# A change to a kernel

A Trainium2 kernel in raw Bass. Each change is traced through the code before it is run; then its result is given, and at the end why.

## The reference

~~~python
import numpy as np
import jax
import jax.numpy as jnp
def _softmax(x, axis=-1):
    return jax.nn.softmax(x, axis=axis)
def _gelu(x):
    return jax.nn.gelu(x, approximate=True)
def _silu(x):
    return jax.nn.silu(x)
def _sigmoid(x):
    return jax.nn.sigmoid(x)
def _layernorm(x, axis=-1, eps=1e-05):
    m = jnp.mean(x, axis=axis, keepdims=True)
    v = jnp.var(x, axis=axis, keepdims=True)
    return (x - m) / jnp.sqrt(v + eps)
def _scatter_add(tgt, idx, src, axis=0):
    return tgt.at[idx].add(src)
def _segment_sum(src, seg, n):
    return jax.ops.segment_sum(src, seg, n)
kernel_name = 'mk_adj_preln_d1_adj_r2_e39c36'
def setup_inputs(seed: int=0):
    np.random.seed(seed)
    _w = jnp.asarray
    def _rec_inputs():
        import jax
        import jax.numpy as jnp
        _gk = jax.random.key(seed)
        x = -0.0005207 + 1.001 * jax.random.normal(jax.random.fold_in(_gk, 1), (4096, 128), jnp.float32)
        _w = (1.0 + jnp.arange(4096, dtype=jnp.float32)) ** (-0.5)
        _w = _w / _w.mean()
        _pij = jnp.clip(0.00390625 * _w[:, None] * _w[None, :], 0.0, 1.0)
        _a = jax.random.uniform(jax.random.fold_in(_gk, 2), (4096, 4096)) < _pij
        adj = _a.astype(jnp.int32)
        return (x, adj)
    x, adj = _rec_inputs()
    def _L0_gnn_setup():
        import jax, jax.numpy as jnp
        import numpy as np
        ALPHA = 0.2
        NEG_INF = -9000000000000000.0
        key = jax.random.key(seed)
        k1, k2, k3, k4 = jax.random.split(key, 4)
        N, F_in, F_out = (4096, 128, 128)
        x = jax.random.normal(k1, (N, F_in), dtype=jnp.float32)
        adj = jax.random.randint(k2, (N, N), 0, 2, dtype=jnp.int32)
        W = jax.random.normal(k3, (F_in, F_out), dtype=jnp.float32) * (1.0 / np.sqrt(F_in))
        a = jax.random.normal(k4, (2 * F_out, 1), dtype=jnp.float32) * 0.05
        return {'x': x, 'adj': adj, 'W': W, 'a': a}
    _L0_gnn_all = _L0_gnn_setup()
    _L0_gnn_in = {k: v for k, v in _L0_gnn_all.items() if k in ('W', 'a')}
    del _L0_gnn_all
    return {'x': x, 'adj': adj, 'L0_gnn_W': _L0_gnn_in['W'], 'L0_gnn_a': _L0_gnn_in['a']}
def reference(x, adj, L0_gnn_W, L0_gnn_a):
    import jax
    import jax.numpy as jnp
    def _L0_gnn_ref(x, adj, W, a):
        import jax, jax.numpy as jnp
        import numpy as np
        ALPHA = 0.2
        NEG_INF = -9000000000000000.0
        h = x @ W
        F_out = h.shape[1]
        a1 = a[:F_out, 0]
        a2 = a[F_out:, 0]
        s1 = h @ a1
        s2 = h @ a2
        e = jax.nn.leaky_relu(s1[:, None] + s2[None, :], negative_slope=ALPHA)
        scores = jnp.where(adj > 0, e, NEG_INF)
        attention = jax.nn.softmax(scores, axis=1)
        h_prime = attention @ h
        return jax.nn.elu(h_prime)
    h = jnp.maximum(_layernorm(x, axis=-1), 0.0)
    x = x + _L0_gnn_ref(h, adj, L0_gnn_W, L0_gnn_a)
    return x
_drawn_inputs = setup_inputs
def setup_inputs(seed=0):
    import zlib
    import numpy as np
    out = dict(_drawn_inputs(seed))
    spreads = {}
    factors = {}
    for name, (base, spread) in spreads.items():
        noise = np.random.default_rng([zlib.crc32(name.encode()), seed]).standard_normal(out[name].shape)
        drawn = base * np.exp(spread * noise) if base else spread * noise
        out[name] = jnp.asarray(drawn.astype(out[name].dtype))
    for name, factor in factors.items():
        out[name] = (out[name] * factor).astype(out[name].dtype)
    return out
~~~

## The kernel

This version passes the check below. Parts that the changes do not touch are left out, as marked.

~~~python
import concourse.bass as bass
from concourse import mybir
from contextlib import ExitStack
def gat_kernel(nc: bass.Bass, x: bass.AP, adj: bass.AP, adjT: bass.AP, W: bass.AP, wT: bass.AP, a: bass.AP,
               out: bass.AP):
    import math
    fp32 = mybir.dt.float32
    fp16 = mybir.dt.float16
    bf16 = mybir.dt.bfloat16
    i32 = mybir.dt.int32
    ALU = mybir.AluOpType
    ACT = mybir.ActivationFunctionType
    AX = mybir.AxisListType
    P = 128
    N, F = x.shape
    T = N // P
    GT = 4
    G = T // GT
    GC = GT * P
    CT = 8
    C = T // CT
    ST = 8
# ... lines 23 to 35 stand in the diff
    LIFT = 2.0 ** 96
    LOGTOP = 12 * math.log(2.0)
# ... lines 38 to 43 stand in the diff
    x_v = x.rearrange("(p t) f -> p t f", p=P)
    out_v = out.rearrange("(p t) f -> p t f", p=P)
    adj_v = adj.rearrange("(p t) n -> t p n", p=P)
    ctx = ExitStack()
    with ctx:
        def sb(name, shape, dt=fp32):
            return ctx.enter_context(nc.sbuf_tensor(name, shape, dt))
# ... lines 51 to 61 stand in the diff
        rstd = sb("rstd", [P, T])
        shift = sb("shift", [P, T])
        ysum = sb("ysum", [P, G + 1])
        square = sb("square", [P, P])
        hsum = sb("hsum", [P, D])
        rest = sb("rest", [P, D])
# ... lines 68 to 84 stand in the diff
        gs = sb("gs", [P, T, 2 * D], fp16)
# ... lines 86 to 105 stand in the diff
        g_res = late[:, GC + 2 * F:GC + 3 * F]
# ... lines 107 to 113 stand in the diff
        adj_in = [sem(f"adj_in{k}") for k in range(R)]
        out_done = sem("out_done")
# ... lines 116 to 153 stand in the diff
        gf_ready = sem("gf_ready")
        g_hi = sem("g_hi")
        g_ready = sem("g_ready")
        mask_ready = sem("mask_ready")
        w_ready = sem("w_ready")
        w_used = sem("w_used")
# ... lines 160 to 169 stand in the diff
        gen_adj = sem("gen_adj")
        gen_step = sem("gen_step")
# ... lines 172 to 175 left out
        gen_num = sem("gen_num")
        gen_min = sem("gen_min")
# ... lines 178 to 183 stand in the diff
            return eng.value_load(flag[0:1, 0:1], min_val=0, max_val=1)
        @block.sync
        def _(sp):
            for c in range(C):
                sp.dma_start(xs[:, c * CT:(c + 1) * CT, :], x_v[:, c * CT:(c + 1) * CT, :]).then_inc(x_in[c], 16)
            for k in range(R):
                sp.dma_start(ring[:, k, :], adjT[k]).then_inc(adj_in[k], 16)
            general = chosen(sp)
            with sp.If(general == 0):
                with sp.Fori(1, S * Q // R) as r:
                    for k in range(R):
# ... lines 195 to 201 stand in the diff
            with sp.If(general == 1):
                for k in range(R):
                    sp.wait_ge(adj_in[k], 16)
                sp.wait_ge(mask_ready, 2)
                sp.dma_start(row_adj, adj_v[0]).then_inc(gen_adj, 16)
                with sp.Fori(1, T) as t:
                    sp.wait_ge(gen_scores, t)
                    sp.dma_start(row_adj, adj_v[t]).then_inc(gen_adj, 16)
        @block.gpsimd
        def _(pool):
            nc.gpsimd.memset(ident[:, :], 0.0).then_inc(ident_zero, 1)
# ... lines 213 to 254 stand in the diff
                step(nc.gpsimd.tensor_tensor(rest[:, :], rest[:, :], hsum_part[:, 1, :], ALU.subtract))
                step(nc.gpsimd.tensor_copy(hsum_part[:, 2, :], rest[:, :]))
                for k in range(3):
# ... lines 258 to 266 stand in the diff
                    pool.dma_start(out_v[:, bass.ds(t, 1), :], g_res.unsqueeze(1)).then_inc(gen_out, 16)
                pool.wait_ge(gen_out, 16 * T)
        @block.tensor
        def _(pe):
            def turn(g):
                pe.wait_ge(xn_pool, g + 1)
                pe.wait_ge(xn_dve, g + 1)
                if g >= 2:
                    pe.wait_ge(yT_ready, g - 1)
# ... lines 276 to 281 stand in the diff
            pe.wait_ge(w_in, 48)
            nc.tensor.matmul(ps[:, 7, 0:2], wT_sb[:, :], a_sb[:, :], start=True, stop=True).then_inc(wa_mm, 1)
            turn(0)
            pe.wait_ge(ww_ready, 1)
            for g in range(G):
# ... lines 287 to 346 stand in the diff
                with pe.Fori(0, T) as t:
                    pe.wait_ge(gen_probs, t + 1)
                    for g in range(G):
                        for k in range(GT):
                            last = nc.tensor.transpose(ps[:, 0, k * P:(k + 1) * P], scores_t[:, g * GT + k, :],
                                                       ident[:, :])
                        last.then_inc(gen_turned, 1)
                        pe.wait_ge(gen_copied, t * G + (g + 1))
                        for k in range(GT):
                            j = g * GT + k
                            last = nc.tensor.matmul(ps[:, 1, 0:F], probs_T[:, k * P:(k + 1) * P], hs[:, j, 0:F],
                                                    start=(j == 0), stop=(j == T - 1))
                    last.then_inc(gen_num, 1)
        @block.scalar
        def _(act):
            act.dma_start(wT_sb[:, :], wT).then_inc(w_in, 16)
            act.dma_start(ww[:, 0:F], W).then_inc(w_in, 16)
            act.dma_start(a_sb[:, :], a).then_inc(w_in, 16)
            def deviations(c):
                act.wait_ge(var_ready, c + 1)
                nc.scalar.activation(std[:, c * CT:(c + 1) * CT], mv[:, c * CT:(c + 1) * CT, 1], ACT.Sqrt,
                                     bias=EPS).then_inc(std_ready, 1)
# ... lines 369 to 375 stand in the diff
                    act.wait_ge(w_ready, (s * Q + (q - MR + 1)) * PB)
                nc.scalar.activation(mask[:, q % MR, :], ring[:, q % R, :], ACT.Relu,
                                     scale=LIFT).then_inc(mask_ready, 1)
# ... lines 379 to 443 stand in the diff
                    nc.scalar.activation(scores, scores, ACT.Exp, bias=neg_max, accum_out=den).then_inc(gen_probs, 1)
                    for g in range(G):
                        act.wait_ge(gen_turned, t * G + (g + 1))
                        nc.scalar.copy(probs_T, ps[:, 0, :]).then_inc(gen_copied, 1)
                    act.wait_ge(gen_min, t + 1)
                    nc.scalar.activation(g_en, g_en, ACT.Exp).then_inc(gen_exp, 1)
        @block.vector
        def _(dve):
            steps = [0]
            def step(ins):
# ... lines 454 to 527 stand in the diff
                    dve.wait_ge(w_used, s * (T - 1) + (jb - WR + 1))
# ... lines 529 to 585 stand in the diff
                    dve.wait_ge(gen_s2, t + 1)
                STEPS = 7
                def row_tile(t, first):
                    done = [0]
                    def gstep(ins):
                        done[0] += 1
                        ins.then_inc(gen_step, 1)
# ... lines 593 to 599 stand in the diff
                    nc.vector.tensor_scalar(neg_max, g_cols[:, 2:3], -1.0, None, ALU.mult).then_inc(gen_scores, 1)
                    dve.wait_ge(gen_probs, t + 1)
                    gstep(nc.vector.reciprocal(g_cols[:, 3:4], den))
                    dve.wait_ge(gen_num, t + 1)
                    if not first:
                        dve.wait_ge(gen_out, 16 * t)
                    gstep(nc.vector.tensor_scalar(g_hp, ps[:, 1, 0:F], g_cols[:, 3:4], None, ALU.mult))
# ... lines 607 to 614 stand in the diff
    return nc
def kernel(x, adj, L0_gnn_W, L0_gnn_a):
# ... lines 617 to 623 left out
    arrays = {
# ... lines 625 to 628 left out
        "wT": _np.ascontiguousarray(W.T),
        "a": _np.ascontiguousarray(a.reshape(2, 128).T),
# ... lines 631 to 637 left out
~~~

## The check

Each version is built for the chip and then run in the instruction-level simulator with its race detector on. The run must end, and the outputs must be finite and agree with the reference within bounds. A version can fail by a data race, a semaphore race, a deadlock, NaN or inf, wrong values, a read of memory that it has not written, or a refusal by the build. The simulator fills memory that was never written with NaN and refuses most reads of bytes that still belong to an earlier tile. The race detector takes semaphore waits and drains, with what follows from them, as order. Queue order serves between TensorE's matmuls and transposes, except in the row-tile case below; on another engine it does not order a compute instruction's write after an earlier compute instruction's read, whatever the distance. It also counts as data races, when nothing orders them, two engines on one PSUM bank and 32-partition quadrant, reads included; two matmuls from different row tiles of one tiling mode into one bank and quadrant; and two Pool instructions in which different Q7 cores both read or both write the same 16 partitions, the cores being counted from each operand's start partition. A wait on an engine's compute instruction covers its earlier compute instructions. Most reads of SBUF or PSUM bytes last written under another tensor's name are refused, padding included.

## Change 1, to the kernel above

~~~diff
--- before.py
+++ after.py
@@ -23,13 +23,17 @@
     S = T // ST
     SC = ST * P
     HB = ST // 2
+    QB = ST // 4
     PB = 2
     Q = T // PB
     PC = PB * SC
     R = 8
     MR = 4
     WR = 8
+    XN = 4
+    HA = 4
     D = F + 1
+    S1, NS2, S2, HC = F + 1, F + 2, F + 3, F + 4
     EPS = 1e-5
     SLOPE = 0.2
     NEG = -9000000000000000.0
@@ -38,6 +42,8 @@
     GSCALE = 1024.0
     TRUNC = 1.0 - 2.0 ** -11
     WARM = 24
+    WARM_A, WARM_B, WARM_C = 10, 4, 16
+    TABLE_AT, MASK1_AT, COPY_AT, ELU_AT, ADD_AT, OUT_AT = 3, 7, 1, 3, 1, 18
     TINY = 2.0 ** -80
     WINDOW = 6.0
     NORM2_MAX, NORM2_MIN = 30.0, 2.0 ** -8
@@ -51,11 +57,10 @@
         def sem(name):
             return ctx.enter_context(nc.semaphore(name))
         xs = sb("xs", [P, T, F])
-        ww = sb("ww", [P, F + 2])
+        ww = sb("ww", [P, HC])
         wT_sb = sb("wT_sb", [P, F])
         a_sb = sb("a_sb", [P, 2])
         ident = sb("ident", [P, P])
-        ones = sb("ones", [P, P])
         bst = sb("bst", [P, T, 6])
         mv = sb("mv", [P, T, 2])
         std = sb("std", [P, T])
@@ -68,17 +73,16 @@
         hsum_part = sb("hsum_part", [P, 3, D], bf16)
         hsum_rows = sb("hsum_rows", [96, D], bf16)
         tiny = sb("tiny", [96, P], bf16)
-        hs = sb("hs", [P, T, F + 2])
-        sc = sb("sc", [P, T, 2])
+        hs = sb("hs", [P, T, HC])
         st = sb("st", [P, 3])
-        m5 = sb("m5", [P, 3])
+        top = sb("top", [3, 1])
         mx = sb("mx", [P, 3])
         bias_cq = sb("bias_cq", [P, 1])
-        neg_m2 = sb("neg_m2", [P, 1])
+        bias_v = sb("bias_v", [P, 1])
         viol = sb("viol", [P, 4])
         flag = sb("flag", [P, 1], i32)
-        cqf = sb("cqf", [P, 2, T])
-        cqp = sb("cqp", [P, 2, T])
+        cqf = sb("cqf", [P, T, 2])
+        cqp = sb("cqp", [P, T, 2])
         vf = sb("vf", [P, T])
         cp = sb("cp", [P, N])
         gf = sb("gf", [P, 2, GT, D])
@@ -86,20 +90,19 @@
         ring = sb("ring", [P, R, PC], i32)
         mask = sb("mask", [P, MR, PC], bf16)
         w = sb("w", [P, WR, SC])
-        XN = 4
         xn = w[:, 0:2, :].rearrange("p b (g k f) -> p (b g) k f", g=2, k=GT)
         yT = w[:, 2, :].rearrange("p (g n) -> p g n", g=2)
         acc = sb("acc", [P, ST, D])
         rt = sb("rt", [P, ST])
         res = sb("res", [P, ST, F])
         en = sb("en", [P, ST, F])
-        late = w[:, 7, :]
         row_adj = ring[:, 0:2, :].rearrange("p k n -> p (k n)")
         scores = w[:, 0:4, :].rearrange("p b n -> p (b n)")
         penalty = ring[:, 2:4, :].rearrange("p k n -> p (k n)").bitcast(fp32)
         scores_t = scores.rearrange("p (q t) -> p t q", t=T)
         s2_bc = cp[:, :]
         s2_bc_t = cp[:, :].rearrange("p (q t) -> p t q", t=T)
+        late = w[:, WR - 1, :]
         probs_T = late[:, 0:GC]
         g_hp = late[:, GC:GC + F]
         g_en = late[:, GC + F:GC + 2 * F]
@@ -107,7 +110,7 @@
         g_cols = late[:, GC + 3 * F:GC + 3 * F + 4]
         neg_max, den = g_cols[:, 0:1], g_cols[:, 1:2]
         ps = ctx.enter_context(nc.psum_tensor("ps", [P, 8, 512], fp32))
-        cqp16 = cqp[:, :, :].bitcast(fp16).rearrange("p c (n h) -> p c n h", h=2)
+        cqp16 = cqp[:, :, :].bitcast(fp16).rearrange("p t (c h) -> p t c h", h=2)
         w16 = [w[:, k, :].bitcast(fp16).rearrange("p (n h) -> p n h", h=2) for k in range(WR)]
         x_in = [sem(f"x_in{c}") for c in range(C)]
         w_in = sem("w_in")
@@ -116,38 +119,40 @@
         last_out = sem("last_out")
         ident_zero = sem("ident_zero")
         ident_ready = sem("ident_ready")
+        consts_ready = sem("consts_ready")
         wa_mm = sem("wa_mm")
         ww_ready = sem("ww_ready")
         norm_ready = sem("norm_ready")
-        dve_step = sem("dve_step")
-        act_step = sem("act_step")
-        pool_step = sem("pool_step")
+        stats_step = sem("stats_step")
         var_ready = sem("var_ready")
         std_ready = sem("std_ready")
-        rstd_ready = sem("rstd_ready")
+        scale_ready = sem("scale_ready")
         xn_pool = sem("xn_pool")
         xn_dve = sem("xn_dve")
         xT_ready = sem("xT_ready")
         yT_ready = sem("yT_ready")
         h_mm = sem("h_mm")
-        h_ready = sem("h_ready")
+        h_act = sem("h_act")
+        h_dve = sem("h_dve")
+        less_one = sem("less_one")
         ysum_ready = sem("ysum_ready")
         hsum_mm = sem("hsum_mm")
         hsum_ready = sem("hsum_ready")
+        hsum_step = sem("hsum_step")
         hrows_ready = sem("hrows_ready")
         st_ready = sem("st_ready")
-        st_t = sem("st_t")
-        max_ready = sem("max_ready")
+        st_turned = sem("st_turned")
+        top_ready = sem("top_ready")
         mx_mm = sem("mx_mm")
         bias_ready = sem("bias_ready")
-        bn_step = sem("bn_step")
-        mx_read = sem("mx_read")
+        mx_ready = sem("mx_ready")
         ones_col = sem("ones_col")
+        dve_step = sem("dve_step")
         flag_ready = sem("flag_ready")
-        ones_ready = sem("ones_ready")
-        v_ready = sem("v_ready")
+        cq_exp = sem("cq_exp")
         cq_hi = sem("cq_hi")
         cq_ready = sem("cq_ready")
+        v_ready = sem("v_ready")
         c_turned = sem("c_turned")
         c_act = sem("c_act")
         c_dve = sem("c_dve")
@@ -160,10 +165,13 @@
         acc_done = sem("acc_done")
         hi_copied = sem("hi_copied")
         acc_ready = sem("acc_ready")
-        fin_step = sem("fin_step")
-        min_ready = sem("min_ready")
-        en_ready = sem("en_ready")
-        res_ready = sem("res_ready")
+        rt_ready = sem("rt_ready")
+        exp_ready = sem("exp_ready")
+        relu_ready = sem("relu_ready")
+        relu_x = sem("relu_x")
+        acc_free = sem("acc_free")
+        last_relu = sem("last_relu")
+        last_res = sem("last_res")
         gen_col = sem("gen_col")
         gen_row = sem("gen_row")
         gen_s2 = sem("gen_s2")
@@ -178,6 +186,11 @@
         gen_exp = sem("gen_exp")
         gen_res = sem("gen_res")
         gen_out = sem("gen_out")
+        G_UNITS = [(0, 2), (2, 4)] + [(t, t + GT) for t in range(GT, T, GT)]
+        UNITS_FOR = [1 + [t for t, _ in G_UNITS].index(jb) if jb in [t for t, _ in G_UNITS] else 0 for jb in range(T)]
+        C_DVE = (0, 2)
+        C_ACT = tuple(g for g in range(G) if g not in C_DVE)
+        DVE_TILES = [1] * (G - 2) + [2, 2]
         block = ctx.enter_context(nc.Block())
         def chosen(eng):
             eng.wait_ge(flag_ready, 1)
@@ -195,7 +208,7 @@
                         sp.wait_ge(mask_ready, r * R + (k - R + 1))
                         sp.dma_start(ring[:, k, :], adjT[r * R + k]).then_inc(adj_in[k], 16)
                 for half in range(2):
-                    sp.wait_ge(res_ready, (S - 1) * 2 + half + 1)
+                    sp.wait_ge(last_res, 2 * half + 2)
                     t = (S - 1) * ST + half * HB
                     sp.dma_start(out_v[:, t:t + HB, :], res[:, half * HB:(half + 1) * HB, :]).then_inc(last_out, 16)
                 sp.wait_ge(last_out, 32)
@@ -213,42 +226,50 @@
             pool.wait_ge(ident_zero, 1)
             nc.gpsimd.affine_select(out=ident[:, :], in_=ident[:, :], compare_op=ALU.not_equal, fill=1.0,
                                     base=0, pattern=[[-1, P]], channel_multiplier=1).then_inc(ident_ready, 1)
-            nc.gpsimd.memset(ones[:, :], 1.0)
-            nc.gpsimd.memset(tiny[:, :], TINY / 32)
-            nc.gpsimd.memset(hsum[:, F:D], float(N)).then_inc(ones_ready, 1)
+            nc.gpsimd.memset(ww[:, F:F + 1], 0.0)
+            nc.gpsimd.memset(hsum[:, F:D], float(N))
+            nc.gpsimd.memset(tiny[:, :], TINY / 32).then_inc(consts_ready, 1)
+            nc.gpsimd.memset(rt[:, :], 0.0).then_inc(acc_free, 1)
             for g in range(G):
-                pool.wait_ge(rstd_ready, 2 * (g // 2 + 1))
+                pool.wait_ge(scale_ready, 2 * (g // 2 + 1))
                 if g >= XN:
                     pool.wait_ge(xT_ready, g - XN + 1)
-                for k in range(GT - 1):
+                for k in range(GT - DVE_TILES[g]):
                     t = g * GT + k
                     last = nc.gpsimd.tensor_scalar(xn[:, g % XN, k, :], xs[:, t, :], rstd[:, t:t + 1],
                                                    shift[:, t:t + 1], ALU.mult, ALU.add)
                 last.then_inc(xn_pool, 1)
+            pool.wait_ge(xn_pool, G)
+            pool.wait_ge(xn_dve, G)
+            for c in range(C):
+                last = nc.gpsimd.tensor_scalar(xs[:, c * CT:(c + 1) * CT, :], xs[:, c * CT:(c + 1) * CT, :], -1.0,
+                                               None, ALU.add)
+            last.then_inc(less_one, 1)
             def g_unit(u):
+                t0, t1 = G_UNITS[u]
                 if u >= 2:
                     pool.wait_ge(g_ready, u - 1)
-                for k in range(GT):
-                    t = u * GT + k
+                for k in range(t1 - t0):
+                    t = t0 + k
                     last = nc.gpsimd.tensor_scalar(gf[:, u % 2, k, :], hs[:, t, 0:D], vf[:, t:t + 1], GSCALE,
                                                    ALU.mult, ALU.mult)
                 last.then_inc(gf_ready, 1)
                 pool.wait_ge(g_hi, u + 1)
-                nc.gpsimd.tensor_tensor(gs[:, u * GT:(u + 1) * GT, D:2 * D], gf[:, u % 2, :, :],
-                                        gs[:, u * GT:(u + 1) * GT, 0:D], ALU.subtract).then_inc(g_ready, 1)
+                nc.gpsimd.tensor_tensor(gs[:, t0:t1, D:2 * D], gf[:, u % 2, 0:t1 - t0, :], gs[:, t0:t1, 0:D],
+                                        ALU.subtract).then_inc(g_ready, 1)
             pool.wait_ge(v_ready, 1)
             pool.wait_ge(ones_col, 1)
             g_unit(0)
             general = chosen(pool)
             with pool.If(general == 0):
-                for u in range(1, G):
+                for u in range(1, len(G_UNITS)):
                     g_unit(u)
                 pool.wait_ge(hsum_ready, 1)
                 steps = [0]
                 def step(ins):
                     steps[0] += 1
-                    ins.then_inc(pool_step, 1)
-                    pool.wait_ge(pool_step, steps[0])
+                    ins.then_inc(hsum_step, 1)
+                    pool.wait_ge(hsum_step, steps[0])
                 step(nc.gpsimd.tensor_copy(hsum_part[:, 0, :], hsum[:, :]))
                 step(nc.gpsimd.tensor_tensor(rest[:, :], hsum[:, :], hsum_part[:, 0, :], ALU.subtract))
                 step(nc.gpsimd.tensor_copy(hsum_part[:, 1, :], rest[:, :]))
@@ -258,9 +279,18 @@
                     last = nc.gpsimd.tensor_copy(hsum_rows[32 * k:32 * k + 32, :], hsum_part[32 * k:32 * k + 32, k, :])
                 last.then_inc(hrows_ready, 1)
                 with pool.Fori(0, S - 1) as s:
-                    pool.wait_ge(res_ready, s * 2 + 2)
-                    pool.dma_start(out_v[:, bass.ds(s * ST, ST), :], res[:, :, :]).then_inc(out_done, 16)
-                pool.wait_ge(out_done, 16 * (S - 1))
+                    pool.wait_ge(relu_ready, s + 1)
+                    nc.gpsimd.tensor_tensor(res[:, :, :], acc[:, :, 0:F], xs[:, bass.ds(s * ST, ST), :],
+                                            ALU.add).then_inc(relu_x, 1)
+                    pool.wait_ge(acc_free, s + 2)
+                    pool.dma_start(out_v[:, bass.ds((s + 1) * ST - ST, ST), :], res[:, :, :]).then_inc(out_done, 16)
+                    pool.wait_ge(out_done, s * 16 + 16)
+                for k in range(4):
+                    b = slice(k * QB, (k + 1) * QB)
+                    pool.wait_ge(last_relu, k + 1)
+                    nc.gpsimd.tensor_tensor(res[:, b, :], res[:, b, :],
+                                            xs[:, (S - 1) * ST + k * QB:(S - 1) * ST + (k + 1) * QB, :],
+                                            ALU.add).then_inc(relu_x, 1)
             with pool.If(general == 1):
                 with pool.Fori(0, T) as t:
                     pool.wait_ge(gen_res, t + 1)
@@ -276,6 +306,9 @@
                 for k in range(GT):
                     last = nc.tensor.transpose(ps[:, g % 2, k * P:(k + 1) * P], xn[:, g % XN, k, :], ident[:, :])
                 last.then_inc(xT_ready, 1)
+            def keep_warm(bank, n):
+                for _ in range(n):
+                    nc.tensor.matmul(ps[:, bank, 0:P], tiny[:, :], tiny[:, :], start=True, stop=True)
             pe.wait_ge(ident_ready, 1)
             for k in range(WARM):
                 nc.tensor.transpose(ps[:, 7, 0:P], ident[:, :], ident[:, :])
@@ -287,60 +320,73 @@
                 if g + 1 < G:
                     turn(g + 1)
                 pe.wait_ge(yT_ready, g + 1)
-                if g >= 2:
-                    pe.wait_ge(h_ready, g - 1)
+                if 2 <= g < HA + 2:
+                    pe.wait_ge(h_act, g - 1)
+                elif g >= HA + 2:
+                    pe.wait_ge(h_dve, g - HA - 1)
                 for k in range(GT):
-                    last = nc.tensor.matmul(ps[:, 2 + 2 * (g % 2) + k // 2, (k % 2) * 256:(k % 2) * 256 + F + 2],
+                    last = nc.tensor.matmul(ps[:, 2 + 2 * (g % 2) + k // 2, (k % 2) * 256:(k % 2) * 256 + HC],
                                             yT[:, g % 2, k * P:(k + 1) * P], ww[:, :], start=True, stop=True)
                 last.then_inc(h_mm, 1)
+            pe.wait_ge(ysum_ready, 1)
+            nc.tensor.matmul(ps[:, 0, 0:F], square[:, :], ww[:, 0:F], start=True, stop=True).then_inc(hsum_mm, 1)
+            pe.wait_ge(consts_ready, 1)
+            pe.wait_ge(h_dve, G - HA - 1)
+            keep_warm(2, WARM_A)
             pe.wait_ge(st_ready, 1)
             pe.wait_ge(norm_ready, 1)
-            nc.tensor.transpose(ps[0:3, 6, 0:P], st[:, :], ident[:, :]).then_inc(st_t, 1)
-            pe.wait_ge(max_ready, 1)
-            nc.tensor.matmul(ps[:, 7, 0:3], m5[0:3, 0:1].to_broadcast([3, P]), ident[0:3, 0:3], start=True,
+            nc.tensor.transpose(ps[0:3, 6, 0:P], st[:, :], ident[:, :]).then_inc(st_turned, 1)
+            keep_warm(2, WARM_B)
+            pe.wait_ge(top_ready, 1)
+            nc.tensor.matmul(ps[:, 7, 0:3], top[:, :].to_broadcast([3, P]), ident[0:3, 0:3], start=True,
                              stop=True).then_inc(mx_mm, 1)
+            keep_warm(2, WARM_C)
             pe.wait_ge(cq_ready, 1)
-            pe.wait_ge(h_ready, G)
-            pe.wait_ge(mx_read, 1)
+            pe.wait_ge(h_dve, G - HA)
+            pe.wait_ge(hsum_ready, 1)
+            pe.wait_ge(mx_ready, 1)
             for g in range(G):
                 for k in range(GT):
                     t = g * GT + k
-                    last = nc.tensor.transpose(ps[:, g, k * P:(k + 1) * P], cqp[:, 0, t:t + 1].to_broadcast([P, P]),
+                    last = nc.tensor.transpose(ps[:, g, k * P:(k + 1) * P], cqp[:, t, 0:1].to_broadcast([P, P]),
                                                ident[:, :])
                 last.then_inc(c_turned, 1)
-            pe.wait_ge(ysum_ready, 1)
-            pe.wait_ge(c_dve, 1)
-            nc.tensor.matmul(ps[:, 0, 0:F], square[:, :], ww[:, 0:F], start=True, stop=True).then_inc(hsum_mm, 1)
-            pe.wait_ge(hsum_ready, 1)
-            pe.wait_ge(c_dve, 4)
-            pe.wait_ge(c_act, 4)
             def super_tile(s, first):
-                for jb in range(T):
-                    if first and jb % GT == 0:
-                        pe.wait_ge(g_ready, jb // GT + 1)
-                    if first and jb == T - 1:
-                        pe.wait_ge(hrows_ready, 1)
-                    pe.wait_ge(w_ready, s * T + (jb + 1))
-                    for i in range(ST):
-                        if jb == 0 and not first and i % HB == 0:
-                            pe.wait_ge(acc_ready, (s - 1) * 2 + (i // HB + 1))
-                        hi = w16[jb % WR][:, i * P:(i + 1) * P, 1]
-                        lo = w16[jb % WR][:, i * P:(i + 1) * P, 0]
-                        nc.tensor.matmul(ps[:, i, 0:2 * D], hi, gs[:, jb, :], start=(jb == 0), stop=False)
-                        if jb == T - 1:
-                            nc.tensor.matmul(ps[:, i, 0:D], tiny[:, :], hsum_rows[:, :], start=False, stop=False)
-                        last = nc.tensor.matmul(ps[:, i, 0:D], lo, gs[:, jb, 0:D], start=False,
-                                                stop=(jb == T - 1))
-                        if jb == T - 1 and i % HB == HB - 1:
-                            last.then_inc(acc_done, 1)
-                    if jb < T - 1:
-                        last.then_inc(w_used, 1)
+                for q in range(Q):
+                    for half in range(2):
+                        if first and q == 0:
+                            pe.wait_ge(c_dve, len([g for g in C_DVE if g // HB <= half]))
+                            pe.wait_ge(c_act, len([g for g in C_ACT if g // HB <= half]))
+                        if q == 0 and not first:
+                            pe.wait_ge(acc_ready, (s - 1) * 2 + (half + 1))
+                        for jb in range(q * PB, (q + 1) * PB):
+                            if half == 0:
+                                if first and UNITS_FOR[jb]:
+                                    pe.wait_ge(g_ready, UNITS_FOR[jb])
+                                if first and jb == T - 1:
+                                    pe.wait_ge(hrows_ready, 1)
+                                pe.wait_ge(w_ready, s * T + (jb + 1))
+                            for i in range(half * HB, (half + 1) * HB):
+                                hi = w16[jb % WR][:, i * P:(i + 1) * P, 1]
+                                lo = w16[jb % WR][:, i * P:(i + 1) * P, 0]
+                                nc.tensor.matmul(ps[:, i, 0:2 * D], hi, gs[:, jb, :], start=(jb == 0), stop=False)
+                                if jb == T - 1:
+                                    nc.tensor.matmul(ps[:, i, 0:D], tiny[:, :], hsum_rows[:, :], start=False,
+                                                     stop=False)
+                                last = nc.tensor.matmul(ps[:, i, 0:D], lo, gs[:, jb, 0:D], start=False,
+                                                        stop=(jb == T - 1))
+                                if jb == T - 1 and i % QB == QB - 1:
+                                    last.then_inc(acc_done, 1)
+                            if jb < T - 1 and half == 1:
+                                last.then_inc(w_used, 1)
             general = chosen(pe)
             with pe.If(general == 0):
                 super_tile(0, True)
                 with pe.Fori(1, S) as s:
                     super_tile(s, False)
             with pe.If(general == 1):
+                pe.wait_ge(c_dve, len(C_DVE))
+                pe.wait_ge(c_act, len(C_ACT))
                 with pe.Fori(0, T) as t:
                     pe.wait_ge(gen_col, t + 1)
                     nc.tensor.matmul(ps[:, 0, 0:P], square[:, :], ident[:, :], start=True, stop=True).then_inc(gen_row, 1)
@@ -369,7 +415,7 @@
             def read_h(g):
                 act.wait_ge(h_mm, g + 1)
                 v = ps[:, 2 + 2 * (g % 2):4 + 2 * (g % 2), :].rearrange("p b (k c) -> p (b k) c", k=2)
-                nc.scalar.copy(hs[:, g * GT:(g + 1) * GT, :], v[:, :, 0:F + 2]).then_inc(h_ready, 1)
+                nc.scalar.copy(hs[:, g * GT:(g + 1) * GT, :], v[:, :, 0:HC]).then_inc(h_act, 1)
             def sanitise(s, q, first):
                 act.wait_ge(adj_in[q % R], 16 * (s * (Q // R) + (q // R + 1)))
                 if not (first and q < MR):
@@ -379,65 +425,78 @@
             deviations(0)
             act.wait_ge(w_in, 48)
             nc.scalar.activation(square[:, :], wT_sb[:, :], ACT.Square, accum_out=st[:, 2:3]).then_inc(norm_ready, 1)
-            deviations(1)
             for g in range(G):
+                if g % 2 == 0 and g // 2 + 1 < C:
+                    deviations(g // 2 + 1)
                 act.wait_ge(xT_ready, g + 1)
                 if g >= 2:
                     act.wait_ge(h_mm, g - 1)
                 nc.scalar.activation(yT[:, g % 2, :], ps[:, g % 2, :], ACT.Relu,
                                      accum_out=ysum[:, g:g + 1]).then_inc(yT_ready, 1)
-                if g % 2 == 0 and g // 2 + 2 < C:
-                    deviations(g // 2 + 2)
-                if g == 4:
-                    nc.scalar.activation(rt[0:1, 0:1], std[0:1, 0:1], ACT.Exp, scale=0.0)
-                if g >= 1:
+                if g == TABLE_AT:
+                    nc.scalar.activation(ysum[0:1, G:G + 1], std[0:1, 0:1], ACT.Exp, scale=0.0)
+                if 1 <= g <= HA:
                     read_h(g - 1)
-            read_h(G - 1)
             sanitise(0, 0, True)
             act.wait_ge(bias_ready, 1)
-            nc.scalar.activation(cqf[:, 0, :], sc[:, :, 0], ACT.Exp, bias=bias_cq[:, :], scale=1.0 - SLOPE)
-            nc.scalar.activation(cqf[:, 1, :], sc[:, :, 1], ACT.Exp, bias=bias_cq[:, :],
-                                 scale=SLOPE - 1.0).then_inc(act_step, 1)
-            act.wait_ge(act_step, 1)
+            act.wait_ge(h_dve, G - HA)
+            nc.scalar.activation(cqf[:, :, :], hs[:, :, S1:S1 + 2], ACT.Exp, bias=bias_cq[:, :],
+                                 scale=1.0 - SLOPE).then_inc(cq_exp, 1)
+            act.wait_ge(cq_exp, 1)
             nc.scalar.mul(cqp16[:, :, :, 1], cqf[:, :, :], TRUNC).then_inc(cq_hi, 1)
-            nc.scalar.activation(vf[:, :], sc[:, :, 1], ACT.Exp, bias=neg_m2[:, :]).then_inc(v_ready, 1)
+            nc.scalar.activation(vf[:, :], hs[:, :, S2], ACT.Exp, bias=bias_v[:, :]).then_inc(v_ready, 1)
             def g_high(u):
+                t0, t1 = G_UNITS[u]
                 act.wait_ge(gf_ready, u + 1)
-                nc.scalar.copy(gs[:, u * GT:(u + 1) * GT, 0:D], gf[:, u % 2, :, :]).then_inc(g_hi, 1)
-            for g in range(1, G, 2):
+                nc.scalar.copy(gs[:, t0:t1, 0:D], gf[:, u % 2, 0:t1 - t0, :]).then_inc(g_hi, 1)
+            for g in C_ACT:
                 act.wait_ge(c_turned, g + 1)
                 nc.scalar.copy(cp[:, g * GC:(g + 1) * GC], ps[:, g, :]).then_inc(c_act, 1)
                 if g == 1:
                     g_high(0)
-                if g == 5:
+                if g == MASK1_AT:
                     sanitise(0, 1, True)
             def copy_high(s):
+                act.wait_ge(acc_free, s + 1)
                 for half in range(2):
-                    act.wait_ge(acc_done, s * 2 + (half + 1))
+                    act.wait_ge(acc_done, s * 4 + (2 * half + 2))
                     b = half * HB
                     nc.scalar.copy(acc[:, b:b + HB, :], ps[:, b:b + HB, 0:D]).then_inc(hi_copied, 1)
-            def exponential(s):
-                for half in range(2):
-                    b = half * HB
-                    act.wait_ge(min_ready, s * 2 + (half + 1))
-                    nc.scalar.activation(en[:, b:b + HB, :], en[:, b:b + HB, :], ACT.Exp).then_inc(en_ready, 1)
+            def elu_parts(s):
+                act.wait_ge(rt_ready, s + 1)
+                for b in range(ST):
+                    last = nc.scalar.activation(en[:, b, :], acc[:, b, 0:F], ACT.Exp, scale=rt[:, b:b + 1])
+                last.then_inc(exp_ready, 1)
+                act.wait_ge(exp_ready, s + 1)
+                for b in range(ST):
+                    last = nc.scalar.activation(acc[:, b, 0:F], acc[:, b, 0:F], ACT.Relu, scale=rt[:, b:b + 1])
+                last.then_inc(relu_ready, 1)
             def pieces(s, first):
                 for q in range(Q):
-                    if first and q % 2 == 1 and q // 2 + 1 < G:
-                        g_high(q // 2 + 1)
+                    if first and q >= 1 and q < len(G_UNITS):
+                        g_high(q)
                     if not first or q >= 2:
                         sanitise(s, q, first)
-                    if q == 1 and not first:
+                    if q == COPY_AT and not first:
                         copy_high(s - 1)
-                    if q == 3 and not first:
-                        exponential(s - 1)
+                    if q == ELU_AT and not first:
+                        elu_parts(s - 1)
             general = chosen(act)
             with act.If(general == 0):
                 pieces(0, True)
                 with act.Fori(1, S) as s:
                     pieces(s, False)
-                copy_high(S - 1)
-                exponential(S - 1)
+                act.wait_ge(acc_free, S)
+                for k in range(4 + 1):
+                    if k < 4:
+                        b = slice(k * QB, (k + 1) * QB)
+                        act.wait_ge(acc_done, (S - 1) * 4 + k + 1)
+                        nc.scalar.copy(acc[:, b, :], ps[:, b, 0:D]).then_inc(hi_copied, 1)
+                    if k >= 1:
+                        act.wait_ge(rt_ready, (S - 1) + k)
+                        for b in range((k - 1) * QB, k * QB):
+                            last = nc.scalar.activation(en[:, b, :], acc[:, b, 0:F], ACT.Exp, scale=rt[:, b:b + 1])
+                        last.then_inc(exp_ready, 1)
             with act.If(general == 1):
                 with act.Fori(0, T) as t:
                     act.wait_ge(gen_scores, t + 1)
@@ -454,74 +513,89 @@
                 steps[0] += 1
                 ins.then_inc(dve_step, 1)
                 dve.wait_ge(dve_step, steps[0])
-            def moments(c):
-                dve.wait_ge(x_in[c], 16)
-                for t in range(c * CT, (c + 1) * CT):
-                    nc.vector.bn_stats(bst[:, t, :], xs[:, t, :]).then_inc(bn_step, 1)
+            def moments(t):
+                if t % CT == 0:
+                    dve.wait_ge(x_in[t // CT], 16)
+                nc.vector.bn_stats(bst[:, t, :], xs[:, t, :]).then_inc(stats_step, 1)
             def aggregate(c):
-                dve.wait_ge(bn_step, (c + 1) * CT)
+                dve.wait_ge(stats_step, (c + 1) * CT)
                 for t in range(c * CT, (c + 1) * CT):
                     last = nc.vector.bn_aggr(mv[:, t, :], bst[:, t, :])
                 last.then_inc(var_ready, 1)
-            def normalise(c):
+            def scales(c):
                 cols = slice(c * CT, (c + 1) * CT)
                 dve.wait_ge(std_ready, c + 1)
-                nc.vector.reciprocal(rstd[:, cols], std[:, cols]).then_inc(rstd_ready, 1)
-                dve.wait_ge(rstd_ready, 2 * c + 1)
+                nc.vector.reciprocal(rstd[:, cols], std[:, cols]).then_inc(scale_ready, 1)
+                dve.wait_ge(scale_ready, 2 * c + 1)
                 nc.vector.scalar_tensor_tensor(shift[:, cols], mv[:, cols, 0], -1.0, rstd[:, cols], ALU.mult,
-                                               ALU.mult).then_inc(rstd_ready, 1)
-                for g in (2 * c, 2 * c + 1):
-                    if g >= XN:
-                        dve.wait_ge(xT_ready, g - XN + 1)
-                    t = g * GT + GT - 1
-                    nc.vector.tensor_scalar(xn[:, g % XN, GT - 1, :], xs[:, t, :], mv[:, t, 0:1],
-                                            rstd[:, t:t + 1], ALU.subtract, ALU.mult).then_inc(xn_dve, 1)
-            moments(0)
+                                               ALU.mult).then_inc(scale_ready, 1)
+            def normalise(g):
+                if g >= XN:
+                    dve.wait_ge(xT_ready, g - XN + 1)
+                for k in range(GT - DVE_TILES[g], GT):
+                    t = g * GT + k
+                    last = nc.vector.tensor_scalar(xn[:, g % XN, k, :], xs[:, t, :], mv[:, t, 0:1],
+                                                   rstd[:, t:t + 1], ALU.subtract, ALU.mult)
+                last.then_inc(xn_dve, 1)
+            for t in range(CT):
+                moments(t)
             aggregate(0)
             for c in range(1, C):
-                moments(c)
-                if c == 2:
+                for k in range(CT):
+                    moments(c * CT + k)
+                    if k == 1:
+                        scales(c - 1)
+                        normalise(2 * c - 2)
+                    if k == 4:
+                        normalise(2 * c - 1)
+                if c == 1:
                     dve.wait_ge(wa_mm, 1)
-                    nc.vector.tensor_copy(ww[:, F:F + 2], ps[:, 7, 0:2]).then_inc(ww_ready, 1)
-                normalise(c - 1)
+                    dve.wait_ge(consts_ready, 1)
+                    nc.vector.tensor_copy(ww[:, S1:S1 + 1], ps[:, 7, 0:1])
+                    nc.vector.tensor_scalar(ww[:, NS2:NS2 + 1], ps[:, 7, 1:2], -1.0, None, ALU.mult)
+                    nc.vector.tensor_copy(ww[:, S2:S2 + 1], ps[:, 7, 1:2]).then_inc(ww_ready, 1)
                 aggregate(c)
-            normalise(C - 1)
-            dve.wait_ge(h_ready, G)
-            nc.vector.tensor_reduce(m5[:, 1:2], hs[:, :, F + 1], AX.X, ALU.min)
-            nc.vector.reduce_max(m5[:, 2:3], hs[:, :, F], AX.X)
-            step(nc.vector.reduce_max(st[:, 1:2], hs[:, :, F + 1], AX.X))
-            nc.vector.scalar_tensor_tensor(st[:, 0:1], m5[:, 1:2], -1.0, m5[:, 2:3], ALU.mult,
-                                           ALU.max).then_inc(st_ready, 1)
-            nc.vector.tensor_copy(sc[:, :, :], hs[:, :, F:F + 2]).then_inc(dve_step, 1)
-            steps[0] += 1
-            dve.wait_ge(st_t, 1)
-            nc.vector.reduce_max(m5[0:3, 0:1], ps[0:3, 6, 0:P], AX.X).then_inc(max_ready, 1)
+            scales(C - 1)
+            normalise(G - 2)
+            normalise(G - 1)
+            for g in range(HA, G):
+                if g == G - 1:
+                    dve.wait_ge(yT_ready, G)
+                    step(nc.vector.reduce_sum(ysum[:, G:G + 1], ysum[:, 0:G], AX.X))
+                    nc.vector.tensor_copy(square[:, :], ysum[:, G:G + 1].to_broadcast([P, P])).then_inc(ysum_ready, 1)
+                dve.wait_ge(h_mm, g + 1)
+                v = ps[:, 2 + 2 * (g % 2):4 + 2 * (g % 2), :].rearrange("p b (k c) -> p (b k) c", k=2)
+                nc.vector.tensor_copy(hs[:, g * GT:(g + 1) * GT, :], v[:, :, 0:HC]).then_inc(h_dve, 1)
+            dve.wait_ge(h_act, HA)
+            dve.wait_ge(h_dve, G - HA)
+            nc.vector.tensor_reduce(st[:, 0:1], hs[:, :, S1:S1 + 2], AX.XY, ALU.max)
+            nc.vector.reduce_max(st[:, 1:2], hs[:, :, S2], AX.X).then_inc(st_ready, 1)
+            nc.vector.memset(hs[:, :, F:D], 1.0).then_inc(ones_col, 1)
+            dve.wait_ge(hsum_mm, 1)
+            nc.vector.tensor_copy(hsum[:, 0:F], ps[:, 0, 0:F]).then_inc(hsum_ready, 1)
+            dve.wait_ge(st_turned, 1)
+            nc.vector.reduce_max(top[:, :], ps[0:3, 6, 0:P], AX.X).then_inc(top_ready, 1)
             dve.wait_ge(mx_mm, 1)
             nc.vector.tensor_scalar(bias_cq[:, :], ps[:, 7, 0:1], SLOPE - 1.0, LOGTOP, ALU.mult, ALU.add)
-            nc.vector.tensor_scalar(neg_m2[:, :], ps[:, 7, 1:2], -1.0, None, ALU.mult).then_inc(bias_ready, 1)
-            nc.vector.tensor_copy(mx[:, :], ps[:, 7, 0:3]).then_inc(mx_read, 1)
+            nc.vector.tensor_scalar(bias_v[:, :], ps[:, 7, 1:2], -1.0, None, ALU.mult).then_inc(bias_ready, 1)
+            nc.vector.tensor_copy(mx[:, :], ps[:, 7, 0:3]).then_inc(mx_ready, 1)
             dve.wait_ge(cq_hi, 1)
             nc.vector.tensor_tensor(cqp16[:, :, :, 0], cqf[:, :, :], cqp16[:, :, :, 1], ALU.subtract).then_inc(cq_ready, 1)
-            dve.wait_ge(mx_read, 1)
+            dve.wait_ge(mx_ready, 1)
             step(nc.vector.tensor_tensor(viol[:, 0:1], mx[:, 0:1], mx[:, 1:2], ALU.add))
             nc.vector.tensor_scalar(viol[:, 1:2], viol[:, 0:1], 1.0 - SLOPE, -WINDOW, ALU.mult, ALU.add)
             nc.vector.tensor_scalar(viol[:, 2:3], mx[:, 2:3], -NORM2_MAX, None, ALU.add)
             step(nc.vector.tensor_scalar(viol[:, 3:4], mx[:, 2:3], -1.0, NORM2_MIN, ALU.mult, ALU.add))
             step(nc.vector.reduce_max(viol[:, 0:1], viol[:, 1:4], AX.X))
             nc.vector.tensor_scalar(flag[:, :], viol[:, 0:1], 0.0, None, ALU.is_gt).then_inc(flag_ready, 1)
-            nc.vector.memset(hs[:, :, F:D], 1.0).then_inc(ones_col, 1)
-            step(nc.vector.reduce_sum(ysum[:, G:G + 1], ysum[:, 0:G], AX.X))
-            nc.vector.tensor_copy(square[:, :], ysum[:, G:G + 1].to_broadcast([P, P])).then_inc(ysum_ready, 1)
-            for g in range(0, G, 2):
+            for g in C_DVE:
                 dve.wait_ge(c_turned, g + 1)
                 nc.vector.tensor_copy(cp[:, g * GC:(g + 1) * GC], ps[:, g, :]).then_inc(c_dve, 1)
-            dve.wait_ge(hsum_mm, 1)
-            dve.wait_ge(ones_ready, 1)
-            nc.vector.tensor_copy(hsum[:, 0:F], ps[:, 0, 0:F]).then_inc(hsum_ready, 1)
-            dve.wait_ge(c_act, 1)
-            dve.wait_ge(c_dve, 4)
             def weights(s, jb, first):
                 q = jb // PB
+                if first and jb == 0:
+                    dve.wait_ge(c_dve, 1)
+                    dve.wait_ge(c_act, 1)
                 if jb % PB == 0:
                     dve.wait_ge(mask_ready, s * Q + (q + 1))
                 if jb >= WR:
@@ -529,57 +603,60 @@
                 elif not first and jb < WR - 1:
                     dve.wait_ge(w_used, (s - 1) * (T - 1) + (T - WR + jb + 1))
                 elif not first:
-                    dve.wait_ge(acc_done, s * 2)
+                    dve.wait_ge(acc_done, s * 4)
                 nc.vector.scalar_tensor_tensor(
-                    w[:, jb % WR, :], cp[:, bass.ds(s * SC, SC)], cqp[:, 1, jb:jb + 1],
+                    w[:, jb % WR, :], cp[:, bass.ds(s * SC, SC)], cqp[:, jb, 1:2],
                     mask[:, q % MR, (jb % PB) * SC:(jb % PB + 1) * SC], ALU.max, ALU.min).then_inc(w_ready, 1)
             def add_low(s):
                 for half in range(2):
                     dve.wait_ge(hi_copied, s * 2 + (half + 1))
                     b = slice(half * HB, (half + 1) * HB)
                     nc.vector.tensor_tensor(acc[:, b, :], acc[:, b, :], ps[:, b, D:2 * D], ALU.add).then_inc(acc_ready, 1)
-            def scale(s):
-                for half in range(2):
-                    b = slice(half * HB, (half + 1) * HB)
-                    dve.wait_ge(acc_ready, s * 2 + (half + 1))
-                    nc.vector.reciprocal(rt[:, b], acc[:, b, F]).then_inc(fin_step, 1)
-                    dve.wait_ge(fin_step, s * 6 + (2 * half + 1))
-                    nc.vector.tensor_tensor(acc[:, b, 0:F], acc[:, b, 0:F],
-                                            rt[:, b].unsqueeze(2).to_broadcast([P, HB, F]), ALU.mult).then_inc(fin_step, 1)
-                    dve.wait_ge(fin_step, s * 6 + (2 * half + 2))
-                    nc.vector.tensor_scalar(en[:, b, :], acc[:, b, 0:F], 0.0, None, ALU.min).then_inc(min_ready, 1)
-            def finish(s):
-                for half in range(2):
-                    b = slice(half * HB, (half + 1) * HB)
-                    dve.wait_ge(en_ready, s * 2 + (half + 1))
-                    nc.vector.scalar_tensor_tensor(acc[:, b, 0:F], acc[:, b, 0:F], 0.0, en[:, b, :], ALU.max,
-                                                   ALU.add).then_inc(fin_step, 1)
-                    dve.wait_ge(fin_step, s * 6 + (5 + half))
-                    nc.vector.scalar_tensor_tensor(res[:, b, :], acc[:, b, 0:F], -1.0,
-                                                   xs[:, bass.ds(s * ST + half * HB, HB), :],
-                                                   ALU.add, ALU.add).then_inc(res_ready, 1)
             def blocks(s, first):
                 for jb in range(T):
                     weights(s, jb, first)
-                    if not first and jb == 1:
+                    if not first and jb == ADD_AT:
                         add_low(s - 1)
-                    if not first and jb == 4:
-                        scale(s - 1)
-                    if not first and jb == 14:
-                        finish(s - 1)
-                if not first:
-                    dve.wait_ge(out_done, 16 * s)
+                    if not first and jb == ADD_AT + 1:
+                        dve.wait_ge(acc_ready, s * 2)
+                        nc.vector.reciprocal(rt[:, :], acc[:, :, F]).then_inc(rt_ready, 1)
+                    if not first and jb == OUT_AT:
+                        dve.wait_ge(exp_ready, s)
+                        dve.wait_ge(relu_x, s)
+                        nc.vector.scalar_tensor_tensor(res[:, :, :], en[:, :, :], 1.0, res[:, :, :], ALU.min,
+                                                       ALU.add).then_inc(acc_free, 1)
             general = chosen(dve)
             with dve.If(general == 0):
                 blocks(0, True)
                 with dve.Fori(1, S) as s:
                     blocks(s, False)
-                add_low(S - 1)
-                scale(S - 1)
-                finish(S - 1)
+                for k in range(4 + 1):
+                    if k < 4:
+                        b = slice(k * QB, (k + 1) * QB)
+                        dve.wait_ge(hi_copied, (S - 1) * 2 + k + 1)
+                        nc.vector.tensor_tensor(acc[:, b, :], acc[:, b, :], ps[:, b, D:2 * D],
+                                                ALU.add).then_inc(acc_ready, 1)
+                        dve.wait_ge(acc_ready, (S - 1) * 2 + k + 1)
+                        nc.vector.reciprocal(rt[:, b], acc[:, b, F]).then_inc(rt_ready, 1)
+                        dve.wait_ge(rt_ready, (S - 1) + k + 1)
+                        if k == 0:
+                            dve.wait_ge(out_done, 16 * (S - 1))
+                        for i in range(k * QB, (k + 1) * QB):
+                            last = nc.vector.tensor_scalar(res[:, i, :], acc[:, i, 0:F], rt[:, i:i + 1], 0.0,
+                                                           ALU.mult, ALU.max)
+                        last.then_inc(last_relu, 1)
+                    if k >= 1:
+                        b = slice((k - 1) * QB, k * QB)
+                        dve.wait_ge(exp_ready, S - 1 + k)
+                        dve.wait_ge(relu_x, S - 1 + k)
+                        nc.vector.scalar_tensor_tensor(res[:, b, :], en[:, b, :], 1.0, res[:, b, :], ALU.min,
+                                                       ALU.add).then_inc(last_res, 1)
             with dve.If(general == 1):
+                dve.wait_ge(less_one, 1)
+                dve.wait_ge(g_ready, 1)
+                dve.wait_ge(c_act, len(C_ACT))
                 with dve.Fori(0, T) as t:
-                    nc.vector.tensor_copy(square[:, :], sc[:, bass.ds(t, 1), 1].to_broadcast([P, P])).then_inc(gen_col, 1)
+                    nc.vector.tensor_copy(square[:, :], hs[:, bass.ds(t, 1), S2].to_broadcast([P, P])).then_inc(gen_col, 1)
                     dve.wait_ge(gen_row, t + 1)
                     nc.vector.tensor_copy(s2_bc_t[:, bass.ds(t, 1), :],
                                           ps[:, 0, 0:P].unsqueeze(1)).then_inc(gen_s2, 1)
@@ -593,7 +670,7 @@
                         dve.wait_ge(gen_step, t * STEPS + done[0])
                     dve.wait_ge(gen_adj, 16 * (t + 1))
                     nc.vector.tensor_scalar(penalty, row_adj, 0.0, NEG, ALU.is_le, ALU.mult)
-                    gstep(nc.vector.tensor_scalar(scores, s2_bc, sc[:, bass.ds(t, 1), 0], None, ALU.add))
+                    gstep(nc.vector.tensor_scalar(scores, s2_bc, hs[:, bass.ds(t, 1), S1], None, ALU.add))
                     gstep(nc.vector.scalar_tensor_tensor(scores, scores, SLOPE, scores, ALU.mult, ALU.max))
                     gstep(nc.vector.tensor_tensor(scores, scores, penalty, ALU.add))
                     gstep(nc.vector.reduce_max(g_cols[:, 2:3], scores, AX.X))
@@ -607,8 +684,8 @@
                     nc.vector.tensor_scalar(g_en, g_hp, 0.0, None, ALU.min).then_inc(gen_min, 1)
                     dve.wait_ge(gen_exp, t + 1)
                     gstep(nc.vector.scalar_tensor_tensor(g_hp, g_hp, 0.0, g_en, ALU.max, ALU.add))
-                    nc.vector.scalar_tensor_tensor(g_res.unsqueeze(1), g_hp.unsqueeze(1), -1.0,
-                                                   xs[:, bass.ds(t, 1), :], ALU.add, ALU.add).then_inc(gen_res, 1)
+                    nc.vector.tensor_tensor(g_res.unsqueeze(1), g_hp.unsqueeze(1), xs[:, bass.ds(t, 1), :],
+                                            ALU.add).then_inc(gen_res, 1)
                 row_tile(0, True)
                 with dve.Fori(1, T) as t:
                     row_tile(t, False)
~~~

### Trace

1. Hunks in order.
- Constants: QB=2, HA=4, and S1, NS2, S2, HC = 129..132. With T=32 this gives S=4, SC=1024, Q=16, D=129.
- Buffers: `ww` and `hs` grow to 132 columns. `ones`, `sc` and `m5` go, `top` [3,1] comes, and `cqf`/`cqp` become [P,T,2].
- Semaphores: renamed and split (h_act, h_dve, acc_free, relu_x, last_res and others). G_UNITS, C_DVE and C_ACT are added.
- SP: waits last_res.
- Pool: constants, rt memset, fewer xn tiles, xs minus 1, nine g units, the ELU add and the output.
- PE: keep_warm in bank 2, the hsum matmul moved, super_tile split by halves, four acc_done.
- ACT: reads h for g 0..3, one exponential for both factors, elu_parts, quarters at the end.
- DVE: interleaved moments, h for g 4..7, the column maxima, the new output and tail.
- General branch: reads hs columns and the reduced xs.

2. Space and new operands. `hs` adds 256 B and `ww` 8 B per partition, while `ones` frees 512 B and `sc` 256 B, so the total shrinks. An h matmul writes columns 0..131 or 256..387 of a 512-column bank, so it fits. `ww[:, F:F+1]` is zeroed by Pool, 129..131 are written by DVE, and 0..127 come from the DMA. DVE waits consts_ready before ww_ready, and PE waits ww_ready and w_in 48. All 132 columns have a writer.

3. Does the prologue deadlock? At c=1 DVE runs `scales(0)`, which needs std_ready 1, then normalise 0 and 1. ww_ready and var_ready 2 follow. ACT at g=0 runs deviations(1), so scales(1) proceeds. At c=3, scales(2) needs ACT at g=2, which needs xT 2 and h_mm 1; PE gets these from xn groups 0 and 1. normalise(4) and (5) need xT 1 and 2. scales(3) needs ACT at g=4, past xT 4 and h_mm 3; groups 0..3 were normalised by c=2. normalise(7) needs xT 4. No cycle appears.

4. h banks. PE at g=2..5 waits h_act 1..4, which are ACT's reads of g 0..3. At g=6 and 7 it waits h_dve 1 and 2, the reads of g 4 and 5. Each names the previous user of the bank pair. DVE waits yT_ready 8 before it reads g=7; that needs only h_mm 6 and turn(7), and turn(7) follows normalise(7), already done.

5. Could keep_warm in bank 2 collide with the DVE read of h? `pe.wait_ge(h_dve, G - HA - 1)` is 3, which covers g=6, the last user of banks 2 and 3. The g=7 read is in banks 4 and 5. The later transposes wait h_dve 4, hsum_ready (bank 0) and mx_ready (bank 7, and by order bank 6). `tiny` is covered by consts_ready.

6. Same-engine reads after writes, which the Trainium skill says queue order does not make safe. ACT reads `hs[:, :, S1:S1+2]`, part of it its own writes; bias_ready comes from DVE after `dve.wait_ge(h_act, HA)`. DVE reads its own `cqp` low halves in weights; its c_turned wait comes from PE, which waited cq_ready. DVE's cp group 2 is read at s=1, after w_used waits that PE gives only past c_dve 2. Pool reads its reduced xs after the hsum_step waits, which cover the earlier `less_one` work. The warm-up exp writes ysum[0,8], and DVE overwrites it only after yT_ready 8.

7. Factors. `cqf` takes exp(0.8*s1+b) and exp(0.8*(-s2)+b), the same values as the old two scales. `tensor_reduce` over AX.XY of the s1 and -s2 columns gives the same maximum as before. The fp16 view splits each fp32 into h=0,1 within [T,2], and `cqp[:, jb, 1:2]` picks the s2 factor. Layouts agree.

8. g units are (0,2),(2,4),(4,8)..(28,32), nine in all. ACT runs g_high(0) after cp group 1 and g_high(q) for q=1..8. PE waits 1 at jb=0, 2 at jb=2, 3 at jb=4 and 9 at jb=28. Pool reuses a gf slot after g_ready u-1. Counts meet.

9. super_tile. At q=0, half 0 waits c_dve 2 and c_act 2 (groups 1 and 3), half 1 waits c_act 6. Both jb of a pair are waited for in half 0, and w_used rises in half 1, in jb order. DVE at jb=8 needs w_used 1, which needs only jb 0 and 1. At jb=30 w_used reaches 31 per tile. At s≥1 slot 7 waits acc_done 4s: i=1,3,5,7 give four per tile. ACT copies banks 0..3 at 4s+2 while PE is in banks 4..7; PE reopens half 0 after acc_ready 2(s-1)+1.

10. Does acc_free mix increments from two engines? Pool's rt memset gives 1. DVE's first increment, at s=1 jb=18, follows exp_ready 1, and ACT got there through `act.wait_ge(acc_free, s + 1)` = 1. So Pool's is ordered first. The values then run 2,3,4, and ACT's final wait is S=4. The memset is also before every reciprocal into rt.

11. ELU in the loop, s=1. DVE adds low after jb=1 (acc_ready 2), waits, and writes rt (rt_ready 1) after jb=2. ACT after q=3 writes en, waits exp_ready 1, then applies relu to acc in place. Pool adds xs (relu_x 1), DVE at jb=18 adds min(en,1), and Pool stores after acc_free 2. Pool waits out_done 16 before reusing res. The next ACT write of acc or en waits acc_free 2, after DVE's read of en and Pool's read of acc. The next rt write follows hi_copied, which covers ACT's rt reads. The value is relu(z)+min(exp z,1)+x-1, which is ELU plus x. ACT needs DVE only to jb=2, whose masks are already made, so nothing cycles.

12. Tail, k=0 and 3. hi_copied starts at 6, acc_ready at 6, rt_ready and exp_ready at 3. Quarter 0 waits 7, 7, 4; quarter 3 waits 10, 10, 7. DVE waits out_done 48 before its first res write. last_relu k+1 releases Pool, relu_x reaches 4..7, and DVE waits 3+k. last_res 2 and 4 release SP's halves. ACT copies quarter k+1 in other banks than DVE reads. Every count is reached.

13. The general branch waits less_one, g_ready and all c copies, and adds xs already reduced by 1, which replaces the -1.0. It is consistent in the printed lines.

14. Weighing: no fault was found. The riskiest new access is ACT's overwrite of acc and en after Pool and DVE read them, closed by `act.wait_ge(acc_free, s + 1)` with DVE's increment behind `dve.wait_ge(relu_x, s)`. The forecast is a pass, with some doubt left for an ordering missed among so many moved waits.

Verdict before the run: it passes the check (chance of passing: 84 in 100).

### Result

The version passed the check.

## Why change 1 passed

A near version failed with a data race:

~~~text
RaceCondition: Single-core race (core 0)
WRITE(xs) without proper synchronization with prior op READ(xs) which is Pool instruction #24, but this WRITE is only synchronized with Pool instructions through #23.
Prior Instruction I-223 :  PL TensorScalarPtr wait:S[xT_ready]>=1 out=[dt.float32@w_set:[[8192, 128], [1, 128]]] in=[dt.float32@xs_set+2048:[[4096, 128], [1, 128]], dt.float32@rstd_set+16:[[32, 128], [1, 1]], dt.float32@shift_set+16:[[32, 128], [1, 1]]] op0=AluOpType.mult reverse0=False op1=AluOpType.add reverse1=False apply_transpose=False is_tensor_scalar_addr=False is_scalar_tensor_tensor=False is_tensor_tensor_scan=False negate_second_output=False 
[cut]
~~~

From that version to this one:

~~~diff
--- before.py
+++ after.py
@@ -240,4 +240,5 @@
                                                    shift[:, t:t + 1], ALU.mult, ALU.add)
                 last.then_inc(xn_pool, 1)
+            pool.wait_ge(xn_pool, G)
             pool.wait_ge(xn_dve, G)
             for c in range(C):
@@ -283,5 +284,5 @@
                                             ALU.add).then_inc(relu_x, 1)
                     pool.wait_ge(acc_free, s + 2)
-                    pool.dma_start(out_v[:, bass.ds(s * ST, ST), :], res[:, :, :]).then_inc(out_done, 16)
+                    pool.dma_start(out_v[:, bass.ds((s + 1) * ST - ST, ST), :], res[:, :, :]).then_inc(out_done, 16)
                     pool.wait_ge(out_done, s * 16 + 16)
                 for k in range(4):
@@ -467,4 +468,5 @@
                     last = nc.scalar.activation(en[:, b, :], acc[:, b, 0:F], ACT.Exp, scale=rt[:, b:b + 1])
                 last.then_inc(exp_ready, 1)
+                act.wait_ge(exp_ready, s + 1)
                 for b in range(ST):
                     last = nc.scalar.activation(acc[:, b, 0:F], acc[:, b, 0:F], ACT.Relu, scale=rt[:, b:b + 1])
~~~

The easiest place to break is Pool's new in-place subtraction of 1 from `xs`. Those bytes are still read by Pool's own `xn` instructions and by DVE's share of them. `pool.wait_ge(xn_dve, G)` covers DVE. For Pool's own reads, `pool.wait_ge(xn_pool, G)` is the line that holds, since the check states that queue order does not order a write after an earlier read outside TensorE.

The near version lacks that line. Its message names the WRITE of `xs` against I-223, which waits `xT_ready` >= 1 and reads `xs_set+2048`. 2048 / 128 = 16, so this is group 4, k=0. Pool's last `xT_ready` wait, 4 at g=7, reaches PE, which had waited `xn_pool` 4, so groups 0 to 3 were covered. Nothing covered groups 4 to 7. Group 4 is the first uncovered one, which fits "only synchronized with Pool instructions through #23".

The other added wait, `act.wait_ge(exp_ready, s + 1)`, orders the in-place Relu write of `acc` after the Exp read of it on ScalarE. Its absence would leave that write unordered after the read. The message does not show it, and that case alone was not run.

The deciding rule comes from the check's text, and the message applies it. The kernel before the change never overwrote `xs`.

On a chip. No chip run of this version is shown, and a pass in the simulator leaves that open.

The trace in hindsight. The forecast was right. The steps that carry it are 10 to 12, the `acc_free`, `exp_ready`, `relu_x` and tail counts, which recount correctly. There is a gap: step 6 follows Pool's later reads of the reduced `xs`, but no step asks whether the subtraction may overwrite `xs` while the `xn` reads are outstanding, and `pool.wait_ge(xn_pool, G)` is never quoted. Step 11 does mention the `exp_ready` wait before the Relu. The pass settles, for the checker, the doubt in step 14 about an ordering missed among moved waits. No step rested on left-out lines.

To carry over. When a change makes an engine overwrite in place a buffer that its own earlier instructions read, look for a wait on the last of those reads, on Pool and ScalarE as much as across engines. Recount which groups the older waits already cover.
